# A change to a kernel

A Trainium2 kernel in raw Bass. Each change is traced through the code before it is run; then its result is given, and at the end why.

## The inputs

From the reference program:

~~~python
kernel_name = 'mk_vit_tower_d2_tok_img256_r4_8f6474'
~~~

The reference program's inputs, by name, type and shape:

~~~text
x: float32 [128, 1, 64, 1000]
L0_tok_weight: float32 [1600, 64]
L0_tok_bias: float32 [64]
L0_attn_Wq: float32 [64, 64]
L0_attn_Wk: float32 [64, 64]
L0_attn_Wv: float32 [64, 64]
L0_attn_Wo: float32 [64, 64]
L0_ffn_router_w1: float32 [64, 32]
L0_ffn_router_b1: float32 [32]
L0_ffn_router_w2: float32 [32, 6]
L0_ffn_router_b2: float32 [6]
L0_ffn_expert_w1: float32 [6, 64, 64]
L0_ffn_expert_b1: float32 [6, 64]
L0_ffn_expert_w2: float32 [6, 64, 64]
L0_ffn_expert_b2: float32 [6, 64]
L0_ffn_expert_w3: float32 [6, 64, 64]
L0_ffn_expert_b3: float32 [6, 64]
L1_attn_Wq_comp: float32 [64, 64]
L1_attn_Wkv_comp: float32 [64, 64]
L1_attn_Wqc: float32 [64, 48]
L1_attn_Wqr: float32 [64, 16]
L1_attn_Wkc: float32 [64, 48]
L1_attn_Wkr: float32 [64, 16]
L1_attn_Wv: float32 [64, 64]
L1_ffn_router_w: float32 [8, 64]
L1_ffn_w1: float32 [8, 64, 64]
L1_ffn_b1: float32 [8, 64]
L1_ffn_w2: float32 [8, 64, 64]
L1_ffn_b2: float32 [8, 64]
~~~

## The kernel

This version passes the check below. Parts that the changes do not touch are left out, as marked.

~~~python
from contextlib import ExitStack
import concourse.bass as bass
import numpy as np
from concourse import mybir
F32 = mybir.dt.float32
F32R = mybir.dt.float32r
BF16 = mybir.dt.bfloat16
ALU = mybir.AluOpType
ACT = mybir.ActivationFunctionType
AX_X = mybir.AxisListType.X
B = 128
R = 64
T = 1000
PW, SW = 25, 12
L = (T - PW) // SW + 1
D = 64
G = 8
NG = B // G
NPAIR = G // 2
HALF = NPAIR * L
E0, E1 = 6, 8
EP = 8
RH = 32
ROPE0 = 48
EPS = 1e-5
BIG = 1e30
CP = 32
NR = 3 * CP
UNIT = 16
NU = B // UNIT
# ... lines 31 to 36 stand in the diff
    count = np.maximum(l, 1).astype(np.float32)
    relu_mask = (l[:, None] <= l[None, :]).astype(np.float32) / count[None, :]
    causal_bias = np.where(l[None, :] <= l[:, None], 0.0, -BIG).astype(np.float32)
    half = (D - ROPE0) // 2
    theta = (np.float32(1.0) / np.power(np.float32(10000.0), np.arange(half, dtype=np.float32) / np.float32(half))).astype(np.float32)
    angle = (np.arange(L, dtype=np.float32)[:, None] * theta[None, :]).astype(np.float32)
    cos, sin = np.cos(angle).astype(np.float32), np.sin(angle).astype(np.float32)
    rope = np.zeros((2, 2, 2, D - ROPE0, L), np.float32)
    place = np.zeros((2, 2, 2, D - ROPE0, 2, D), np.float32)
    for r in range(D - ROPE0):
        rope[:, 0, :, r], rope[:, 1, :, r] = cos[:, r // 2], sin[:, r // 2]
        for s in (0, 1):
            place[:, 0, s, r, s, ROPE0 + r] = 1.0
            place[:, 1, s, r, s, ROPE0 + r + 1 - 2 * (r % 2)] = 1.0 - 2.0 * (r % 2)
    out = {
        "c_ident": np.eye(128, dtype=np.float32),
        "c_relu_mask": relu_mask,
# ... lines 54 to 69 left out
def in_groups(step, first=0):
    for g in range(first, NG):
        step(g)
def exists(g):
    return 0 <= g < NG
def wait(eng, sem, value):
    if value > 0:
        eng.wait_ge(sem, value)
# ... lines 78 to 80 left out
class Chain:
    def __init__(self, eng, sem):
        self.eng, self.sem, self.k = eng, sem, 0
# ... lines 84 to 86 left out
    def settle(self):
        if self.k:
            self.eng.wait_ge(self.sem, self.k)
# ... lines 90 to 94 left out
def slots(t, g):
    return t[:, g * G:g * G + G, :]
# ... lines 97 to 100 left out
def build(nc, A, out):
    with ExitStack() as ctx:
        def sb(name, shape, dt=F32):
            return ctx.enter_context(nc.sbuf_tensor(name, shape, dt))
        psum = ctx.enter_context(nc.psum_tensor("bank", [128, 8, 512], F32))
# ... lines 106 to 112 left out
        ident = sb("ident", [128, 128])
        ident16 = sb("ident16", [128, 128], BF16)
        def sem(name):
            return ctx.enter_context(nc.semaphore(name))
        attn = [relu_weights(nc, A, sb, sem, ident), rope_weights(nc, A, sb, sem, ident)]
# ... lines 118 to 123 left out
        with ExitStack() as inner:
            P = stage_patches(nc, A, inner, sem, banks, h, stats, ident, ident16, attn, moe, norm[0])
        Z = zeroed_tiles(sb, sem)
        R = stage_relu_attention(nc, ctx, sem, psum, h, stats, ident, attn, norm[0], norm[1], Z, P)
        with ExitStack() as inner:
            M = stage_moe(nc, inner, sem, psum, h, stats, ident, ident16, 0, moe[0], norm[1], norm[2], Z, R, None, moe[1])
            S = stage_rope_attention(nc, inner, sem, psum, h, stats, ident, attn[1], norm[2], norm[3], Z, M)
        with ExitStack() as inner:
            N = stage_moe(nc, inner, sem, psum, h, stats, ident, ident16, 1, moe[1], norm[3], None, Z, S, out, None)
        S.behind = N
        with nc.Block() as block:
            @block.sync
            def _(sp):
                P.sync(sp)
                N.sync(sp)
            @block.gpsimd
            def _(pool):
                for stage in (P, R, M, S, N):
                    stage.gpsimd(pool)
            @block.scalar
            def _(act):
                p, r, m, s, n = (stage.scalar(act) for stage in (P, R, M, S, N))
# ... lines 146 to 166 left out
            def _(pe):
                p, r, m, s, n = (stage.tensor(pe) for stage in (P, R, M, S, N))
# ... lines 169 to 208 left out
            def _(dve):
                p, r, m, s, n = (stage.vector(dve) for stage in (P, R, M, S, N))
# ... lines 211 to 234 left out
def zeroed_tiles(sb, sem):
    Z = Tiles()
    Z.v = [sb(f"v{p}", [128, NPAIR * 2 * D]) for p in range(4)]
    Z.pt = [sb(f"pt{p}", [128, G, L]) for p in (0, 1)]
    Z.cp = sb("cp", [L, 2 * G, 3, CP], BF16)
    Z.ct = [sb(f"ct{p}", [128, G, L], BF16) for p in (0, 1)]
    Z.rh = sb("rh", [2 * RH + 1, HALF])
    Z.pool_cleared, Z.dve_cleared = sem("z_pool_cleared"), sem("z_dve_cleared")
    return Z
def stage_patches(nc, A, stack, new_sem, banks, h, stats, ident, ident16, attn, moe, following):
    def sb(name, shape, dt=F32):
        return stack.enter_context(nc.sbuf_tensor(name, shape, dt))
    def sem(name):
        return new_sem(name)
    x = A["x"].rearrange("(k s) o r t -> (s o r) k t", s=2)
    image = [sb(f"image{p}", [128, NPAIR, T]) for p in range(3)]
    cols = [sb(f"cols{p}", [128, SW, UNIT // 2, NBLOCK]) for p in (0, 1)]
    weight = sb("tok_weight", [128, PW, D])
    bias = sb("tok_bias", [128, 1])
# ... lines 254 to 260 stand in the diff
    stored = sem("patches_stored")
    own = sem("patches_own")
    sum_bank = [banks[0:2], banks[2:4]]
    turn_bank = banks[4:6]
    w = A["L0_tok_weight"].rearrange("(r c) d -> r c d", c=PW)
    b1 = A["L0_tok_bias"].rearrange("(d a) -> d a", a=1)
    def sync(sp):
        def load(g):
            for q in (0, 1):
                sp.dma_start(image[g % 3][:, 2 * q:2 * q + 2, :], x[:, NPAIR * g + 2 * q:NPAIR * g + 2 * q + 2, :]).then_inc(loaded[g % 3][q], 16)
        for g in range(3):
            load(g)
        def step(g):
            if exists(g + 3):
                sp.wait_ge(parted, 2 * g + 2)
                load(g + 3)
        in_groups(step)
        for W in moe:
            W.load(sp)
    def gpsimd(pool):
        for W in (*attn, *moe):
            W.clear(pool)
        for f in range(AHEAD):
# ... lines 284 to 290 stand in the diff
        act.wait_ge(consts, 3 * 16)
        for u in range(NU):
            act.wait_ge(summed, u + 1)
            if u >= 2:
                act.wait_ge(turned, u - 1)
            for s in (0, 1):
                act.activation(fm[u % 2][s][:], sum_bank[u % 2][s][:, 0:HALF], ACT.Gelu, bias=bias[:]).then_inc(activated, 1)
            if u == 0:
                for W in attn:
                    W.load(act)
            yield
    def tensor(pe):
        pe.wait_ge(weights, 2 * 16)
        def turn(u):
            if u == 0:
                pe.wait_ge(consts, 3 * 16)
            if u >= 1:
                pe.wait_ge(stored, u)
            for s in (0, 1):
                pe.wait_ge(activated, 2 * u + 1 + s)
                for j in range(NPAIR):
                    mm = pe.transpose(turn_bank[s][0:L, 128 * j:128 * j + 128], fm[u % 2][s][:, L * j:L * j + L], ident[:])
            mm.then_inc(turned, 1)
        def window(u, c, s, t, j0, j1):
            m = c // SW
            return pe.matmul(sum_bank[u % 2][s][t * D:(t + 1) * D, L * j0:L * j1], weight[s * R:(s + 1) * R, c, :],
                             cols[u % 2][s * R:(s + 1) * R, c % SW, 2 * j0 + t:2 * j1:2, m:m + L],
# ... lines 318 to 329 stand in the diff
                    pe.wait_ge(activated, 2 * u - 2)
                for c in range(PW):
                    if u == NU - 1 and c == 9:
                        turn(u - 1)
                    if u == NU - 1 and c in (13, 18):
                        yield
                    for s in (0, 1):
                        for t in (0, 1):
                            mm = window(u, c, s, t, 0, NPAIR)
            mm.then_inc(summed, 1)
            if 1 <= u < NU - 1:
                turn(u - 1)
            if u in MULTIPLY_IN:
                k = MULTIPLY_IN.index(u)
                for i in (0, 1):
                    attn[i].multiply(pe, k, banks[6 + i])
            yield
        turn(NU - 1)
    def vector(dve):
        scale = following.scale(dve, 0)
        def part(g, q):
            u, k = g // 2, NPAIR * (g % 2) + 2 * q
            dve.wait_ge(loaded[g % 3][q], g // 3 * 16 + 16)
# ... lines 353 to 359 stand in the diff
            for s in (0, 1):
                ins = dve.tensor_copy(h[:, UNIT * u + s:UNIT * u + UNIT:2, :], turn_bank[s][0:L, :].rearrange("p (b d) -> p b d", d=D))
            ins.then_inc(stored, 1)
        def statistics(g):
            dve.wait_ge(stored, g // 2 + 1)
            for b in range(G):
                ins = dve.bn_stats(slot(stats, g, b), slot(h, g, b))
            ins.then_inc(following.counted, 1)
        for i in range(4):
            part(i // 2, i % 2)
        dve.wait_ge(consts, 3 * 16)
        dve.tensor_copy(ident16[:], ident[:]).then_inc(own, 1)
        for u in range(NU):
            if u + 1 < NU:
                for i in range(4):
                    part(2 * u + 2 + i // 2, i % 2)
            if u == NU - 2:
# ... lines 377 to 392 left out
    P = Tiles()
    P.sync, P.gpsimd, P.scalar, P.tensor, P.vector = sync, gpsimd, scalar, tensor, vector
    P.parted, P.activated, P.stored = parted, activated, stored
    return P
class LayerNorm:
# ... lines 398 to 413 left out
    def scale(self, dve, part):
        first, end = ((0,) + self.ends)[part:part + 2]
        cols = slice(G * first, G * end)
        even, odd = self.stats[:, cols, 1], self.stats[:, cols, 4]
        var, d, q = (self.tmp[:, i, cols] for i in range(3))
# ... lines 419 to 422 left out
        self.mark(dve.scalar_tensor_tensor(q, self.stats[:, cols, 2], EPS * D, self.stats[:, cols, 5], ALU.add, ALU.add))
        self.link(dve, dve.tensor_tensor(d, even, odd, ALU.subtract))
        yield
        self.mark(dve.scalar_tensor_tensor(self.mean[:, cols], d, -0.5, even, ALU.mult, ALU.add))
        self.link(dve, dve.scalar_tensor_tensor(var, d, float(n * n) / D / D, d, ALU.mult, ALU.mult))
        self.link(dve, dve.scalar_tensor_tensor(var, q, 1.0 / D, var, ALU.mult, ALU.add))
        yield
        self.link(dve, dve.tensor_scalar(d.bitcast(bits), var.bitcast(bits), 1, None, ALU.arith_shift_right))
        self.link(dve, dve.tensor_scalar(d.bitcast(bits), d.bitcast(bits), -1, 0x5F3759DF, ALU.mult, ALU.add))
# ... lines 432 to 435 left out
        self.link(dve, dve.scalar_tensor_tensor(q, q, -10.0 / 3, q, ALU.add, ALU.mult))
        self.link(dve, dve.scalar_tensor_tensor(d, q, 5.0, d, ALU.add, ALU.mult))
# ... lines 438 to 440 left out
        dve.scalar_tensor_tensor(self.rstd[:, cols], q, 1.5 * 0.375, d, ALU.add, ALU.mult).then_inc(self.scaled, 1)
# ... lines 442 to 447 left out
    def normalise(self, pool, g):
# ... lines 449 to 451 left out
        pool.tensor_tensor(self.centred[:], slots(self.h, g), mean.broadcast_to([L, G, D]), ALU.subtract).then_inc(self.shifted, 1)
        pool.wait_ge(self.shifted, g + 1)
        if self.halves:
            pool.tensor_tensor(self.rows(g).rearrange("p (j s) d -> p s j d", s=2), self.centred[:].rearrange("p (s j) d -> p s j d", s=2),
                               self.rstd[:, G * g:G * g + G].rearrange("p (s j) -> p s j", s=2).unsqueeze(3).broadcast_to([L, 2, NPAIR, D]),
# ... lines 457 to 459 left out
def relu_weights(nc, A, sb, sem, ident):
# ... lines 461 to 466 left out
    loaded, cleared, in_bank, placed = sem("ra_loaded"), sem("ra_cleared"), sem("ra_in_bank"), sem("ra_placed")
# ... lines 468 to 470 left out
    def load(eng):
        for i, n in enumerate(("L0_attn_Wq", "L0_attn_Wk", "L0_attn_Wv", "L0_attn_Wo")):
            eng.dma_start(raw[:, i, :], A[n]).then_inc(loaded, 16)
        eng.dma_start(W.mask[:], A["c_relu_mask"]).then_inc(loaded, 16)
    def multiply(pe, k, bank):
        if k == 0:
            pe.wait_ge(loaded, 5 * 16)
            for s in (0, 1):
                pe.matmul(bank[s * D:(s + 1) * D, s * D:(s + 1) * D], raw[:, 0, :], raw[:, 1, :], start=True, stop=True)
            pe.transpose(bank[0:D, 3 * D:4 * D], raw[:, 3, :], ident[0:D, 0:D]).then_inc(in_bank, 1)
        else:
            pe.wait_ge(placed, 3)
            for s in (0, 1):
                mm = pe.matmul(bank[s * D:(s + 1) * D, s * D:(s + 1) * D], raw[:, 2, :], wo_t[:], start=True, stop=True)
            mm.then_inc(in_bank, 1)
    def place(dve, k, bank):
        dve.wait_ge(cleared, 2)
        dve.wait_ge(in_bank, k + 1)
        for s in (0, 1):
            block = slice(s * D, (s + 1) * D)
            dve.tensor_copy((W.vo if k else W.qk)[block, block], bank[block, block]).then_inc(placed, 1)
        if k == 0:
            dve.tensor_copy(wo_t[:], bank[0:D, 3 * D:4 * D]).then_inc(placed, 1)
# ... lines 494 to 496 left out
def rope_weights(nc, A, sb, sem, ident):
# ... lines 498 to 505 left out
    loaded, cleared, in_bank, placed = sem("sa_loaded"), sem("sa_cleared"), sem("sa_in_bank"), sem("sa_placed")
    def clear(pool):
        pool.memset(W.w[:], 0.0).then_inc(cleared, 1)
    def load(eng):
        for i, n in enumerate(("L1_attn_Wq_comp", "L1_attn_Wkv_comp")):
            eng.dma_start(comp[:, i, :], A[n]).then_inc(loaded, 16)
        for i, n in enumerate(("L1_attn_Wqc", "L1_attn_Wkc")):
            eng.dma_start(heads[:, i, 0:ROPE0], A[n]).then_inc(loaded, 16)
        for i, n in enumerate(("L1_attn_Wqr", "L1_attn_Wkr")):
            eng.dma_start(heads[:, i, ROPE0:D], A[n]).then_inc(loaded, 16)
        eng.dma_start(heads[:, 2, :], A["L1_attn_Wv"]).then_inc(loaded, 16)
        eng.dma_start(W.rope[:], A["c_rope"]).then_inc(loaded, 16)
        eng.dma_start(W.place[:], A["c_place"]).then_inc(loaded, 16)
        eng.dma_start(W.bias[:], A["c_causal_bias"]).then_inc(loaded, 16)
    def multiply(pe, k, bank):
        if k == 0:
            pe.wait_ge(loaded, 10 * 16)
            for i in (0, 1):
                mm = pe.transpose(bank[0:D, D * i:D * i + D], comp[:, i, :], ident[0:D, 0:D])
            mm.then_inc(in_bank, 1)
        else:
            pe.wait_ge(placed, 1)
            for i in range(3):
                for s in (0, 1):
                    mm = pe.matmul(bank[s * D:(s + 1) * D, D * i:D * i + D], comp_t[:, min(i, 1), :], heads[:, i, :], start=True, stop=True)
            mm.then_inc(in_bank, 1)
    def place(dve, k, bank):
        dve.wait_ge(in_bank, k + 1)
        if k == 0:
            dve.tensor_copy(comp_t[:], bank[0:D, 0:2 * D].rearrange("p (i d) -> p i d", d=D)).then_inc(placed, 1)
            return
        dve.wait_ge(cleared, 1)
        for s in (0, 1):
            rows, cols = slice(s * D, (s + 1) * D), slice(s * D, (s + 1) * D)
            for i in (0, 1):
                dve.tensor_copy(W.w[rows, i, s * D:s * D + ROPE0], bank[rows, D * i:D * i + ROPE0]).then_inc(placed, 1)
                for a in (0, 1):
                    at = D * i + (2 * a + s) * (D - ROPE0)
                    dve.tensor_copy(W.w[rows, 2, at:at + D - ROPE0], bank[rows, D * i + ROPE0:D * i + D]).then_inc(placed, 1)
            dve.tensor_copy(W.w[rows, 3, cols], bank[rows, 2 * D:3 * D]).then_inc(placed, 1)
# ... lines 546 to 548 left out
def stage_relu_attention(nc, stack, new_sem, psum, h, stats, ident, weights, mine, following, Z, before):
    def sb(name, shape, dt=F32):
        return stack.enter_context(nc.sbuf_tensor(name, shape, dt))
    def sem(name):
        return new_sem("ra_" + name)
    xt = [sb(f"ra_xt{p}", [128, HALF]) for p in (0, 1)]
    q = [sb(f"ra_q{p}", [128, HALF]) for p in (0, 1)]
    W = weights[0]
# ... lines 557 to 569 left out
    added = sem("added")
    def gpsimd(pool):
        pool.wait_ge(before.parted, 4 * NU)
# ... lines 573 to 577 left out
        def step(f):
            wait(pool, x_turned, f - 2)
            mine.normalise(pool, f)
        for f in range(AHEAD, NG):
            step(f)
# ... lines 583 to 589 left out
    def scalar(act):
        def copy_x(g):
            act.wait_ge(x_turned, g + 1)
            act.activation(xt[g % 2][:], x_bank[:, 0:HALF], ACT.Copy).then_inc(x_ready, 1)
        def copy_qv(g):
            act.wait_ge(q_done, g + 1)
            wait(act, scored, g - 1)
            act.activation(q[g % 2][:], q_bank[:, 0:HALF], ACT.Copy).then_inc(q_ready, 1)
# ... lines 598 to 606 left out
        def step(g):
            if exists(g + 2):
                copy_x(g + 2)
            if exists(g + 1):
                copy_qv(g + 1)
        for g in range(NG):
            step(g)
            yield
    def tensor(pe):
        def turn(g):
# ... lines 617 to 620 left out
            for j in range(NPAIR):
                mm = pe.transpose(x_bank[:, L * j:L * j + L], mine.rows(g)[:, 2 * j:2 * j + 2, :], ident[0:L, 0:L])
            mm.then_inc(x_turned, 1)
        def project(g):
            if g == 0:
                for w in weights:
# ... lines 627 to 629 left out
            pe.matmul(q_bank[:, 0:HALF], W.qk[:], xt[g % 2][:], start=True, stop=True).then_inc(q_done, 1)
            wait(pe, v_ready, g)
            for j in range(NPAIR):
                mm = pe.matmul(v_bank[0:L, 128 * j:128 * j + 128], xt[g % 2][:, L * j:L * j + L], W.vo[:], start=True, stop=True)
            mm.then_inc(v_done, 1)
        def image(b):
            at = 128 * (b % NPAIR) + D * (b // NPAIR)
            return slice(at, at + D)
        def mix(g):
            pe.wait_ge(v_ready, g + 1)
            pe.wait_ge(weighed, g + 1)
            wait(pe, added, g - 1)
# ... lines 642 to 652 left out
        def score(g):
# ... lines 654 to 657 left out
            for j in range(NPAIR):
                at = slice(L * j, L * j + L)
                for s in (0, 1):
                    rows = slice(s * D, (s + 1) * D)
                    mm = pe.matmul(s_bank[:, NPAIR * s + j, :], xt[g % 2][rows, at], q[g % 2][rows, at], start=True, stop=True)
# ... lines 663 to 675 left out
    def vector(dve):
# ... lines 677 to 681 left out
        def add(g):
            dve.wait_ge(mixed, g + 1)
            dve.tensor_tensor(slots(h, g), o_bank[g % 2][0:L, :].rearrange("p (b d) -> p b d", d=D), slots(h, g), ALU.add).then_inc(added, 1)
        def statistics(g):
            dve.wait_ge(added, g + 1)
# ... lines 687 to 694 left out
        for g in range(NG):
# ... lines 696 to 699 left out
            if exists(g - 1):
                add(g - 1)
# ... lines 702 to 709 left out
        add(NG - 1)
    R = Tiles()
    R.gpsimd, R.scalar, R.tensor, R.vector = gpsimd, scalar, tensor, vector
    R.added = added
    return R
def stage_rope_attention(nc, stack, new_sem, psum, h, stats, ident, W, mine, following, Z, before):
    def sb(name, shape, dt=F32):
        return stack.enter_context(nc.sbuf_tensor(name, shape, dt))
    def sem(name):
        return new_sem("sa_" + name)
    w, rope, bias = W.w, W.rope, W.bias
    xt = [sb(f"sa_xt{p}", [128, HALF]) for p in (0, 1)]
    turned = sb("sa_turned", [128, NPAIR, L])
    qk = [sb(f"sa_qk{p}", [128, 2, HALF]) for p in (0, 1)]
# ... lines 724 to 732 left out
    qk_bank, p_bank = psum[:, 2:4, 0:HALF], psum[0:L, 4:6, 0:HALF]
# ... lines 734 to 754 left out
    added = sem("added")
    SCALE = float(D) ** -0.5
    S = Tiles()
    def gpsimd(pool):
        def step(f):
            wait(pool, x_turned, f - 2)
            mine.normalise(pool, f)
        in_groups(step, AHEAD)
# ... lines 763 to 765 left out
    def scalar(act):
        def copy_x(g):
            act.wait_ge(x_turned, g + 1)
            act.activation(xt[g % 2][:], xo_bank[:, 0:HALF], ACT.Copy).then_inc(x_ready, 1)
# ... lines 770 to 809 left out
    def tensor(pe):
        def turn(g):
# ... lines 812 to 814 left out
            for j in range(NPAIR):
                mm = pe.transpose(xo_bank[:, L * j:L * j + L], mine.rows(g)[:, 2 * j:2 * j + 2, :], ident[0:L, 0:L])
            mm.then_inc(x_turned, 1)
        def project(g):
            x = xt[g % 2][:]
# ... lines 820 to 824 left out
            pe.matmul(rv_bank[:, 0:HALF], w[:, 2, :], x, start=True, stop=True).then_inc(r_done, 1)
        def place(g):
            pe.wait_ge(r_turned, g + 1)
            for i in (0, 1):
                rows = slice(i * D, (i + 1) * D)
                mm = pe.matmul(qk_bank[:, i, :], W.place[rows, :], turned[rows].rearrange("p j l -> p (j l)"), start=False, stop=True)
            mm.then_inc(qk_done, 1)
        def project_v(g):
            pe.wait_ge(r_turned, g + 1)
            for j in range(NPAIR):
                mm = pe.matmul(rv_bank[0:L, 128 * j:128 * j + 128], xt[g % 2][:, L * j:L * j + L], w[:, 3, :], start=True, stop=True)
            mm.then_inc(v_done, 1)
        def score(g):
            pe.wait_ge(qk_ready, g + 1)
            wait(pe, biased, g)
            for j in range(NPAIR):
                at = slice(L * j, L * j + L)
                for s in (0, 1):
                    rows = slice(s * D, (s + 1) * D)
                    mm = pe.matmul(s_bank[:, NPAIR * s + j, :], qk[g % 2][rows, 0, at], qk[g % 2][rows, 1, at], start=True, stop=True)
            mm.then_inc(scored, 1)
        def turn_p(g):
            wait(pe, p_ready, g)
            pe.wait_ge(raised, G * g + G)
            if g == 0:
                pe.wait_ge(before.added, NG)
            for b in range(G):
                mm = pe.transpose(p_bank[:, b // NPAIR, L * (b % NPAIR):L * (b % NPAIR) + L], prob[g % 2][:, b, :], ident[0:L, 0:L])
            mm.then_inc(p_turned, 1)
        def image(b):
            at = 128 * (b % NPAIR) + D * (b // NPAIR)
            return slice(at, at + D)
# ... lines 857 to 901 left out
    def vector(dve):
        def rope_parts(g):
            dve.wait_ge(r_done, g + 1)
            wait(dve, qk_done, g)
            dve.tensor_tensor(turned[:], rv_bank[:, 0:HALF].rearrange("p (j l) -> p j l", l=L),
                              rope[:].unsqueeze(1).broadcast_to([128, NPAIR, L]), ALU.mult).then_inc(r_turned, 1)
        def mask(g):
            dve.wait_ge(scored, g + 1)
            wait(dve, raised, G * g - G)
            dve.tensor_tensor(masked[g % 2][:], s_bank, bias[:].unsqueeze(1).broadcast_to([L, G, L]), ALU.add).then_inc(biased, 1)
# ... lines 912 to 915 left out
        def add(g):
# ... lines 917 to 923 left out
            dve.tensor_tensor(slots(h, g), mixed_sb[:], slots(h, g), ALU.add).then_inc(added, 1)
# ... lines 925 to 928 left out
        def statistics(g):
            dve.wait_ge(added, g + 1)
# ... lines 931 to 937 left out
        for g in range(NG):
# ... lines 939 to 950 left out
            if exists(g - 1):
                add(g - 1)
# ... lines 953 to 961 left out
        add(NG - 1)
    S.gpsimd, S.scalar, S.tensor, S.vector = gpsimd, scalar, tensor, vector
    S.qk_ready, S.v_ready, S.biased, S.scaled, S.added = qk_ready, v_ready, biased, scaled, added
    return S
def moe_weights(nc, A, sb, sem, layer):
    last = layer == 1
    E = E1 if last else E0
# ... lines 969 to 990 left out
    W.loaded, W.cleared, W.prepared = sem(tag + "loaded"), sem(tag + "cleared"), sem(tag + "prepared")
# ... lines 992 to 997 left out
    def load(eng):
        def get(dst, src):
            W.n_loads += 1
            eng.dma_start(dst, src).then_inc(W.loaded, 16)
        w_in, b_in = A["L1_ffn_w1" if last else "L0_ffn_expert_w1"], A["L1_ffn_b1" if last else "L0_ffn_expert_b1"]
        w_out, b_out = A["L1_ffn_w2" if last else "L0_ffn_expert_w3"], A["L1_ffn_b2" if last else "L0_ffn_expert_b3"]
        eng.wait_ge(W.cleared, len(zeroed))
# ... lines 1005 to 1027 left out
    def prepare(dve):
# ... lines 1029 to 1034 left out
        dve.wait_ge(W.loaded, W.n_loads * 16)
        link(dve.tensor_copy(W.sel[:], W.sel_raw[:]))
        yield
        for j in range(3):
            src = W.bo_raw if j == 0 else W.bo_rest
            link(dve.tensor_copy(W.bo_part[:], src[:]))
            if j == 0:
                link(dve.tensor_scalar(W.bo_sum[:], W.bo_part[:], W.part[:, j:j + 1], None, ALU.mult))
            else:
                link(dve.scalar_tensor_tensor(W.bo_sum[:], W.bo_part[:], W.part[:, j:j + 1], W.bo_sum[:], ALU.mult, ALU.add))
            if j < 2:
                link(dve.tensor_tensor(W.bo_rest[:], src[:], W.bo_part[:], ALU.subtract))
# ... lines 1047 to 1051 left out
def stage_moe(nc, stack, new_sem, psum, h, stats, ident, ident16, layer, W, mine, following, Z, before, out, later):
    last = layer == 1
    E = E1 if last else E0
    NP = E // 2
    LAST = NP - 1
    FRONT = 4
# ... lines 1058 to 1075 left out
    def sem(name):
        return new_sem(f"m{layer}_{name}")
    xt = [sb(f"xt{p}", [128, HALF]) for p in range(FRONT + 2)]
    h1 = [sb(f"h1_{n}", [128, 2, HALF]) for n in range(RING)]
    h2 = None if last else [sb(f"h2_{n}", [128, 2, HALF]) for n in range(RING)]
    hm = [sb(f"hm{k}", [128, 2, HALF]) for k in range(NP)]
    osb = sb("osb", [128, HALF])
# ... lines 1083 to 1089 left out
    fin = [sb(f"fin{p}", [L, G, D]) for p in (0, 1)] if last else None
    if last:
        back, front, h1_bank, cb_bank = psum[:, 0, :], psum[:, 1, :], psum[:, 2:4, 0:HALF], psum[:, 6:8, 0:HALF]
        o_banks = [psum[:, 4, 0:HALF], psum[:, 5, 0:HALF]]
    else:
        h1_bank, cb_bank, h2_bank = psum[:, 0:2, 0:HALF], psum[:, 2:4, 0:HALF], psum[:, 6:8, 0:HALF]
        front = back = psum[:, 4, :]
# ... lines 1097 to 1099 left out
    def turn_bank(f):
        return psum[:, (0, 2, 3, 2, 0)[f], :] if last and f <= FRONT else front
# ... lines 1102 to 1105 left out
    r_ready = sem("r_ready")
    routed = sem("routed")
    lg_read = sem("lg_read")
    exp_a, exp_in, exp_b = sem("exp_a"), sem("exp_in"), sem("exp_b")
    cw_ready, rest_ready, rounded = sem("cw_ready"), sem("rest_ready"), sem("rounded")
    cp_ready = sem("cp_ready")
    c_turned = sem("c_turned")
    c_ready = sem("c_ready")
    h1_done, h1_ready = sem("h1_done"), sem("h1_ready")
    h2_done, h2_ready = sem("h2_done"), sem("h2_ready")
    cb_done = sem("cb_done")
    hm_ready = sem("hm_ready")
    o_pairs = sem("o_pairs")
    o_done = sem("o_done")
    o_even = sem("o_even")
    o_ready = sem("o_ready")
    o_turned = sem("o_turned")
# ... lines 1123 to 1137 stand in the diff
            if last and f > FRONT + 1:
                pool.wait_ge(hm_ready, NP * (f - FRONT - 2) + 1)
            mine.normalise(pool, f)
        in_groups(step, AHEAD)
        if following is not None:
            pool.wait_ge(normed, NG)
            for f in range(AHEAD):
                following.normalise(pool, f)
    def scalar(act):
        def copy_x(f):
            act.wait_ge(x_turned, f + 1)
            if last:
                wait(act, o_ready, f - FRONT - 1)
            else:
                wait(act, h1_done, (f - FRONT - 1) * NP)
            act.activation(xt[f % len(xt)][:], turn_bank(f)[:, 0:HALF], ACT.Copy).then_inc(x_ready, 1)
        def router_hidden(f):
# ... lines 1155 to 1158 left out
            act.activation(rh[0:2 * RH, :], front[0:2 * RH, 0:HALF], ACT.Relu, bias=W.br1[:]).then_inc(r_ready, 1)
# ... lines 1160 to 1176 left out
        def combine(g):
            act.wait_ge(c_turned, g + 1)
            wait(act, o_done, g - 1)
            act.activation(ct[g % 2][0:NR, :, :], back[0:NR, 0:G * L // 2].bitcast(BF16).rearrange("p (b l) -> p b l", l=L),
# ... lines 1181 to 1193 left out
        def output(g):
            act.wait_ge(o_done, g + 1)
            wait(act, o_turned, g)
            act.activation(osb[:], o_bank[:, 0:HALF], ACT.Copy).then_inc(o_ready, 1)
# ... lines 1198 to 1216 left out
        for g in range(NG):
            f = g + FRONT
            for k in range(NP):
# ... lines 1220 to 1229 left out
                if not last:
                    if k == 0:
                        if exists(f):
                            copy_x(f)
                        if exists(g - 1):
                            output(g - 1)
                        if exists(f):
                            router_hidden(f)
                    if (g % 2, k) == (1, 2) and exists(f):
                        exponents((g + 3) // 2)
                if (g % 2, k) == SECOND and exists(g + 2):
                    weight_of_second(g // 2 + 1)
                if k == COMBINE and exists(g + 1):
                    combine(g + 1)
                if last:
                    if k == 0 and g and exists(f):
# ... lines 1246 to 1252 stand in the diff
        def turn(f):
            pe.wait_ge(normed, f + 1)
            if last and f <= FRONT:
                if f in (0, FRONT):
                    pe.wait_ge(before.scaled, NG if f else NG - 4)
                elif f < 3:
                    pe.wait_ge(before.qk_ready, NG)
                else:
                    pe.wait_ge(x_ready, 2)
            elif last or f < FRONT:
                wait(pe, lg_read, f)
            else:
                pe.wait_ge(c_ready, f - FRONT + 1)
            for j in range(NPAIR):
                mm = pe.transpose(turn_bank(f)[:, L * j:L * j + L], mine.rows(f)[:, 2 * j:2 * j + 2, :], ident[0:L, 0:L])
            mm.then_inc(x_turned, 1)
        def router(f):
            pe.wait_ge(x_ready, f + 1)
            pe.matmul(front[0:2 * RH, 0:HALF], W.wr[:], xt[f % len(xt)][:], start=True, stop=True).then_inc(r_done, 1)
        def logits(f):
# ... lines 1273 to 1275 left out
            for j in range(NPAIR):
                o = front[0:L, 2 * EP * j:2 * EP * j + 2 * EP]
                if last:
                    mm = pe.matmul(o, xt[f % len(xt)][:, L * j:L * j + L], W.wr[:], start=True, stop=True)
# ... lines 1280 to 1282 left out
        def turn_combine(g):
            pe.wait_ge(cp_ready, g // 2 + 1)
            if g >= 2:
                pe.wait_ge(added, g - 1)
# ... lines 1287 to 1290 left out
            for b in range(G):
                mm = pe.transpose(back[0:NR, b * L // 2:(b + 1) * L // 2].bitcast(BF16),
                                  cp[:, G * (g % 2) + b].rearrange("p i c -> p (i c)"), ident16[0:L, 0:L])
            mm.then_inc(c_turned, 1)
        def layer1(g, k):
            n = g * NP + k
            wait(pe, h1_ready, n)
            for s in (0, 1):
                rows = slice(s * D, (s + 1) * D)
                for e in (0, 1):
                    mm = pe.matmul(h1_bank[e * D:(e + 1) * D, s, :], W.w1[rows, 2 * k + e, :], xt[g % len(xt)][rows, :], start=True, stop=True)
            mm.then_inc(h1_done, 1)
        def spread(g, k):
# ... lines 1304 to 1306 left out
            for s in (0, 1):
                rows = slice(s * D, (s + 1) * D)
# ... lines 1309 to 1312 left out
        def layer2(g, k):
# ... lines 1314 to 1316 left out
            for s in (0, 1):
                for e in (0, 1):
                    rows, at = slice(e * D, (e + 1) * D), (e + s) % 2
                    mm = pe.matmul(h2_bank[at * D:(at + 1) * D, s, :], W.w2[rows, k, :], h1[n % RING][rows, s, :], start=True, stop=True)
            mm.then_inc(h2_done, 1)
        def sum_pair(g, k):
            pe.wait_ge(hm_ready, g * NP + k + 1)
            if k == 0:
                wait(pe, o_ready, g)
                if g == 0 and not last:
                    pe.wait_ge(before.added, NG)
            for s in (0, 1):
                cols = slice(s * D, (s + 1) * D)
                if last:
                    for e in (0, 1):
                        rows = slice(e * D, (e + 1) * D)
                        mm = pe.matmul(o_banks[e][cols, :], W.wo[rows, 0, k, :], hm[k][rows, s, :], start=(k == 0), stop=False)
                else:
                    mm = pe.matmul(o_bank[cols, 0:HALF], W.wo[:, s, k, :], hm[k][:, s, :], start=(k == 0), stop=False)
            mm.then_inc(o_pairs, 1)
        def finish_sum(g):
            for s in (0, 1):
                cols = slice(s * D, (s + 1) * D)
                if last:
                    for e in (0, 1):
                        rows = slice(e * D, (e + 1) * D)
                        mm = pe.matmul(o_banks[e][cols, :], W.bo[rows, :], ct[g % 2][rows, s:G:2, :], start=False, stop=True)
                else:
                    mm = pe.matmul(o_bank[cols, 0:HALF], W.bo[0:NR, :], ct[g % 2][0:NR, s:G:2, :], start=False, stop=True)
            mm.then_inc(o_done, 1)
        def turn_output(g):
            pe.wait_ge(o_ready, g + 1)
            if not last and exists(g + 1 + FRONT):
                pe.wait_ge(lg_read, g + 2 + FRONT)
            else:
                pe.wait_ge(c_ready, min(g + 2, NG))
# ... lines 1353 to 1359 stand in the diff
            turn(0)
            yield
            turn(1)
            yield
            pe.wait_ge(before.v_ready, NG)
            logits(0)
            yield
            turn(2)
            logits(1)
            yield
            logits(2)
            turn(3)
            yield
            logits(3)
            pe.wait_ge(x_ready, FRONT)
            layer1(0, 0)
            yield
# ... lines 1377 to 1387 left out
        def pair_before(g, k, step):
            if k:
                step(g, k - 1)
            elif exists(g - 1):
                step(g - 1, LAST)
        def step0(g):
            f = g + FRONT
            for k in range(NP):
# ... lines 1396 to 1400 left out
                if (g, k) == (0, 0):
                    pe.wait_ge(before.added, NG - 1)
# ... lines 1403 to 1455 left out
    def vector(dve):
# ... lines 1457 to 1460 left out
        def take_logits(f):
            dve.wait_ge(routed, f + 1)
            bank = front[0:L, 0:G * EP].rearrange("p (b e) -> p b e", e=EP)[:, :, 0:E]
            here = lg[f // 2 % 2][:, G * (f % 2):G * (f % 2) + G, :]
            if last:
                dve.tensor_copy(here, bank).then_inc(lg_read, 1)
                return
            ch(dve.tensor_reduce(top[:, f % 2, :], bank, AX_X, ALU.max))
            dve.tensor_tensor(here, bank, wide(top[:, f % 2, :], G), ALU.subtract).then_inc(lg_read, 1)
        def split(n, i):
            at = slice(i * EP, i * EP + E)
# ... lines 1472 to 1489 left out
        def route_last(n, r):
            src = lg[n % 2]
            second = small[:, 2, :]
            ch.settle()
            if r == 0:
                dve.wait_ge(lg_read, 2 * n + 2)
                ch(dve.tensor_reduce(small[:, 0, :], src[:], AX_X, ALU.max))
                ch.mark(dve.tensor_tensor(src[:], src[:], wide(small[:, 0, :]), ALU.subtract))
            if r == 1:
                ch.mark(dve.scalar_tensor_tensor(idx[:], src[:], 0.0, firsts, ALU.is_ge, ALU.mult))
            if r == 2:
# ... lines 1501 to 1503 left out
                ch(dve.scalar_tensor_tensor(rest[:], s1[:], -BIG, src[:], ALU.mult, ALU.add))
# ... lines 1505 to 1512 left out
            if r == 5:
                dve.wait_ge(exp_b, n + 1)
                ch.mark(dve.tensor_scalar(small[:, 6, :], small[:, 3, :], 0.5, 0.5, ALU.mult, ALU.add))
                ch(dve.tensor_scalar(small[:, 7, :], small[:, 3, :], -0.5, 0.5, ALU.mult, ALU.add))
                ch.mark(dve.tensor_tensor(s1[:], s1[:], wide(small[:, 6, :]), ALU.mult))
                ch(dve.tensor_tensor(s2[:], s2[:], wide(small[:, 7, :]), ALU.mult))
                dve.tensor_tensor(cw[:], s1[:], s2[:], ALU.add).then_inc(cw_ready, 1)
# ... lines 1520 to 1522 left out
        def route(n, k):
            second = small[:, 2, :]
            ch.settle()
            if k == 0:
                dve.wait_ge(lg_read, 2 * n + 2)
                dve.wait_ge(exp_a, n + 1)
                ch.mark(dve.tensor_reduce(small[:, 5, :], ev[:], AX_X, ALU.add))
# ... lines 1530 to 1532 left out
            if k == 1:
                ch.mark(dve.reciprocal(small[:, 6, :], small[:, 5, :]))
                ch(dve.scalar_tensor_tensor(rest[:], s1[:], -4.0, ev[:], ALU.mult, ALU.add))
                ch(dve.tensor_reduce(second, rest[:], AX_X, ALU.max))
                dve.scalar_tensor_tensor(small[:, 3, :], second, -1.0, small[:, 6, :], ALU.add, ALU.mult).then_inc(exp_in, 1)
# ... lines 1538 to 1542 left out
            if k == 3:
                dve.wait_ge(exp_b, n + 1)
                ch(dve.tensor_scalar(small[:, 5, :], small[:, 4, :], 1.0, None, ALU.add))
                ch(dve.reciprocal(small[:, 6, :], small[:, 5, :]))
                ch.mark(dve.tensor_tensor(small[:, 7, :], small[:, 4, :], small[:, 6, :], ALU.mult))
            if k == 4:
                ch.mark(dve.tensor_tensor(s1[:], s1[:], wide(small[:, 6, :]), ALU.mult))
                ch(dve.tensor_tensor(s2[:], s2[:], wide(small[:, 7, :]), ALU.mult))
                ch.mark(dve.tensor_tensor(cw[:], s1[:], s2[:], ALU.add))
            if k >= 5:
                split(n, k - 5)
        def weigh(g, k):
            n = g * NP + k
            dve.wait_ge(cb_done, n + 1)
            dve.wait_ge(h1_ready if last else h2_ready, n + 1)
            wait(dve, o_pairs, n + 1 - NP)
            src = h1 if last else h2
            dve.tensor_tensor(hm[k][:], cb_bank, src[n % RING][:], ALU.mult).then_inc(hm_ready, 1)
        def output(g):
            dve.wait_ge(o_done, g + 1)
            wait(dve, o_turned, g)
# ... lines 1564 to 1569 stand in the diff
                dve.wait_ge(sent[g % 2], g // 2 * 16)
            dst = fin[g % 2][:] if last else slots(h, g)
            dve.tensor_tensor(dst, back[0:L, :].rearrange("p (b d) -> p b d", d=D), slots(h, g), ALU.add).then_inc(added, 1)
        def statistics(g):
            dve.wait_ge(added, g + 1)
            for b in range(G):
                ins = dve.bn_stats(slot(stats, g, b), slot(h, g, b))
            ins.then_inc(following.counted, 1)
        def count(g):
            dve.wait_ge(before.added, g + 1)
            mine.count(dve, g)
        prepare = None if last else later.prepare(dve)
        scale_mine = [mine.scale(dve, part) for part in (1, 2)]
        scale_next = [] if last else [following.scale(dve, part) for part in (0, 1)]
        take_logits(0)
        yield
        take_logits(1)
# ... lines 1587 to 1618 left out
        def step(g):
            f = g + FRONT
            for k in range(NP):
                if k == 1 and last and exists(g - 1):
                    output(g - 1)
                if k == (2 if last else 1) and exists(f):
                    take_logits(f)
                if k == 3 and exists(g - 1) and last:
                    residual(g - 1)
                for r in (FIRST_ROUTE if g == 0 else ROUTE).get((g % 2, k), ()):
                    if exists(2 * pair_of(g, r)):
                        (route_last if last else route)(pair_of(g, r), r)
                if not last and g % 2 == 1 and k and exists(g - 4 + k):
                    statistics(g - 4 + k)
                if k == 1 and exists(g - 1) and not last:
                    residual(g - 1)
                if (g, k) in PREPARE:
                    go(prepare, 1)
                for part, pieces in enumerate(SCALE_MINE):
                    go(scale_mine[part], pieces.get((g, k), 0))
                for part, pieces in enumerate(SCALE_NEXT):
                    go(scale_next[part], pieces.get((g, k), 0))
                weigh(g, k)
                if (g, k) in COUNT:
# ... lines 1643 to 1653 stand in the diff
    return M
_INS = [
    "x", "L0_tok_weight", "L0_tok_bias", "L0_attn_Wq", "L0_attn_Wk", "L0_attn_Wv", "L0_attn_Wo",
    "L0_ffn_router_w1", "L0_ffn_router_b1", "L0_ffn_router_w2", "L0_ffn_router_b2",
    "L0_ffn_expert_w1", "L0_ffn_expert_b1", "L0_ffn_expert_w2", "L0_ffn_expert_b2", "L0_ffn_expert_w3", "L0_ffn_expert_b3",
    "L1_attn_Wq_comp", "L1_attn_Wkv_comp", "L1_attn_Wqc", "L1_attn_Wqr", "L1_attn_Wkc", "L1_attn_Wkr", "L1_attn_Wv",
    "L1_ffn_router_w", "L1_ffn_w1", "L1_ffn_b1", "L1_ffn_w2", "L1_ffn_b2",
]
def kernel(**inputs):
    import concourse.bacc as _bacc
    from concourse.bass_utils import run_bass_kernel_spmd as _run
    nc = _bacc.Bacc("TRN2", target_bir_lowering=False, num_devices=1)
    arrays, A = {}, {}
    for name in _INS:
        a = np.ascontiguousarray(inputs[name])
        arrays[f"in_{name}_dram"] = a
        A[name] = nc.dram_tensor(f"in_{name}_dram", a.shape, mybir.dt.from_np(a.dtype), kind="ExternalInput").ap()
# ... lines 1671 to 1677 left out
~~~

## The check

Each version is built for the chip and then run in the instruction-level simulator with its race detector on. The run must end, and the outputs must be finite and agree with the reference within bounds. A version can fail by a data race, a semaphore race, a deadlock, NaN or inf, wrong values, a read of memory that it has not written, or a refusal by the build. The simulator fills memory that was never written with NaN and refuses most reads of bytes that still belong to an earlier tile.

## Change 1, to the kernel above

~~~diff
--- before.py
+++ after.py
@@ -31,6 +31,7 @@
 NBLOCK = L + (PW - 1) // SW
 MULTIPLY_IN, SCALE_IN = (2, 3), (4, 5)
 RING = 3
+FIRST = 9
 AHEAD = 3
 def constants():
     l = np.arange(L)
@@ -254,7 +255,8 @@
     fm = [[sb(f"tok_fm{p}{s}", [128, HALF]) for s in (0, 1)] for p in (0, 1)]
     loaded = [[sem(f"image_loaded{p}{q}") for q in (0, 1)] for p in range(3)]
     weights, consts = sem("weights_loaded"), sem("consts_loaded")
-    parted = sem("image_parted")
+    parted, half_parted = sem("image_parted"), sem("image_half_parted")
+    later_weights = sem("later_weights_loaded")
     summed = sem("patches_summed")
     activated = sem("patches_activated")
     turned = sem("patches_turned")
@@ -284,7 +286,10 @@
             following.normalise(pool, f)
     def scalar(act):
         for s in (0, 1):
-            act.dma_start(weight[s * R:(s + 1) * R, :, :], w).then_inc(weights, 16)
+            act.dma_start(weight[s * R:(s + 1) * R, 0:FIRST, :], w[:, 0:FIRST, :]).then_inc(weights, 16)
+        act.wait_ge(loaded[0][0], 16)
+        for s in (0, 1):
+            act.dma_start(weight[s * R:(s + 1) * R, FIRST:PW, :], w[:, FIRST:PW, :]).then_inc(later_weights, 16)
         for s in (0, 1):
             act.dma_start(bias[s * D:(s + 1) * D, :], b1).then_inc(consts, 16)
         act.dma_start(ident[:], A["c_ident"]).then_inc(consts, 16)
@@ -318,12 +323,16 @@
                              start=(c == 0), stop=(c == PW - 1))
         for u in range(NU):
             if u == 0:
-                for j in (0, 2):
-                    pe.wait_ge(parted, j + 2)
+                for j0, j1 in ((0, 1), (1, NPAIR)):
+                    pe.wait_ge(parted if j0 else half_parted, NPAIR if j0 else 1)
                     for c in range(PW):
+                        if j0 == 0 and c == SW // 2:
+                            pe.wait_ge(parted, 1)
+                        if j0 == 0 and c == FIRST:
+                            pe.wait_ge(later_weights, 2 * 16)
                         for s in (0, 1):
                             for t in (0, 1):
-                                mm = window(u, c, s, t, j, j + 2)
+                                mm = window(u, c, s, t, j0, j1)
             else:
                 pe.wait_ge(parted, 4 * u + 4)
                 if u >= 2:
@@ -353,7 +362,12 @@
             if u >= 2:
                 dve.wait_ge(summed, u - 1)
             src, dst = image[g % 3][:, 2 * q:2 * q + 2, :], cols[u % 2][:, :, k:k + 2, :]
-            dve.tensor_copy(dst[:, :, :, 0:NBLOCK - 1], src[:, :, 0:(NBLOCK - 1) * SW].rearrange("p k (m c) -> p c k m", c=SW))
+            blocks = src[:, :, 0:(NBLOCK - 1) * SW].rearrange("p k (m c) -> p c k m", c=SW)
+            if g == 0 and q == 0:
+                dve.tensor_copy(dst[:, 0:SW // 2, :, 0:NBLOCK - 1], blocks[:, 0:SW // 2]).then_inc(half_parted, 1)
+                dve.tensor_copy(dst[:, SW // 2:SW, :, 0:NBLOCK - 1], blocks[:, SW // 2:SW])
+            else:
+                dve.tensor_copy(dst[:, :, :, 0:NBLOCK - 1], blocks)
             dve.tensor_copy(dst[:, 0, :, NBLOCK - 1:NBLOCK], src[:, :, (NBLOCK - 1) * SW:(NBLOCK - 1) * SW + 1]).then_inc(parted, 1)
         def store(u):
             dve.wait_ge(turned, u + 1)
@@ -1123,15 +1137,19 @@
     added = sem("added")
     chain = sem("chain")
     sent = [sem(f"sent{p}") for p in (0, 1)] if last else None
+    def store_half(eng, i):
+        b = G * (NG - 1) + NPAIR * i
+        eng.dma_start(out.rearrange("b l d -> l b d")[:, b:b + NPAIR, :], fin[1][:, NPAIR * i:NPAIR * (i + 1), :]).then_inc(sent[1], 16)
     def sync(sp):
         if last:
             dst = out.rearrange("b l d -> l b d")
-            def step(g):
+            for g in range(NG - 1):
                 sp.wait_ge(added, g + 1)
                 sp.dma_start(dst[:, G * g:G * g + G, :], fin[g % 2][:]).then_inc(sent[g % 2], 16)
-            in_groups(step)
+            sp.wait_ge(added, NG)
+            store_half(sp, 0)
             for p in (0, 1):
-                sp.wait_ge(sent[p], NG // 2 * 16)
+                sp.wait_ge(sent[p], (NG // 2 + p) * 16)
     def gpsimd(pool):
         def step(f):
             wait(pool, x_turned, f - 2)
@@ -1246,7 +1264,10 @@
                         copy_x(f)
                     if g % 2 and k < 3 and exists(g + 1):
                         round_part((g + 1) // 2, k)
-        if not last:
+        if last:
+            act.wait_ge(added, NG + 1)
+            store_half(act, 1)
+        else:
             yield
             output(NG - 1)
     def tensor(pe):
@@ -1353,7 +1374,13 @@
             if g == NG - 1:
                 pe.wait_ge(added, g)
             for j in range(NPAIR):
-                mm = pe.transpose(back[0:L, 128 * j:128 * j + 128], osb[:, L * j:L * j + L], ident[:])
+                bank = back
+                if last and g == NG - 1 and j >= 2:
+                    bank = front
+                    if j == 2:
+                        mm.then_inc(o_turned, 1)
+                        pe.wait_ge(o_ready, NG + 1)
+                mm = pe.transpose(bank[0:L, 128 * j:128 * j + 128], osb[:, L * j:L * j + L], ident[:])
             mm.then_inc(o_turned, 1)
         pe.wait_ge(prepared, W.n_prepared)
         if last:
@@ -1564,6 +1591,19 @@
             dve.tensor_tensor(osb[:], o_banks[0], xt[g % len(xt)][:], ALU.add).then_inc(o_even, 1)
             dve.wait_ge(o_even, g + 1)
             dve.tensor_tensor(osb[:], o_banks[1], osb[:], ALU.add).then_inc(o_ready, 1)
+        def output_half(i):
+            g, cols = NG - 1, slice(i * HALF // 2, (i + 1) * HALF // 2)
+            dve.wait_ge(o_done, g + 1)
+            wait(dve, o_turned, g)
+            dve.tensor_tensor(osb[:, cols], o_banks[0][:, cols], xt[g % len(xt)][:, cols], ALU.add).then_inc(o_even, 1)
+            dve.wait_ge(o_even, g + 1 + i)
+            dve.tensor_tensor(osb[:, cols], o_banks[1][:, cols], osb[:, cols], ALU.add).then_inc(o_ready, 1)
+        def residual_half(i):
+            g, images = NG - 1, slice(NPAIR * i, NPAIR * (i + 1))
+            dve.wait_ge(o_turned, g + 1 + i)
+            dve.wait_ge(sent[1], g // 2 * 16)
+            dve.tensor_tensor(fin[1][:, images, :], (front if i else back)[0:L, 256 * i:256 * (i + 1)].rearrange("p (b d) -> p b d", d=D), slots(h, g)[:, images, :],
+                              ALU.add).then_inc(added, 1)
         def residual(g):
             dve.wait_ge(o_turned, g + 1)
             if last and g >= 2:
@@ -1643,11 +1683,14 @@
                     count(COUNT[g, k])
         in_groups(step)
         if last:
-            output(NG - 1)
+            for i in (0, 1):
+                output_half(i)
+            for i in (0, 1):
+                residual_half(i)
         else:
             statistics(NG - 2)
             yield
-        residual(NG - 1)
+            residual(NG - 1)
     M = Tiles()
     M.sync, M.gpsimd, M.scalar, M.tensor, M.vector = sync, gpsimd, scalar, tensor, vector
     M.added, M.x_ready = added, x_ready
~~~

### Trace

1. The hunks in order:
 - Constant `FIRST = 9`.
 - Patches: new semaphores `half_parted` and `later_weights`.
 - Scalar: the `tok_weight` load is split at tap 9, with a wait on `loaded[0][0]` between the two parts.
 - Tensor, `u == 0`: pairs (0,1) and (1,4) replace (0,2) and (2,4), with waits at taps 6 and 9.
 - Vector `part`: the first image copy is split in two over `c`.
 - MoE: `store_half`, and sync's last store and final counts (`sent`, `added`, `fin[1]`).
 - MoE scalar tail: a wait on `added` and a DMA.
 - `turn_output`: pairs 2 and 3 of the last group go to `front`.
 - `output_half` and `residual_half`, then their calls in place of `output(NG - 1)` and `residual(NG - 1)`.

2. Constants: T=1000, PW=25, SW=12 give L=82 and NBLOCK=82+2=84. G=8, NG=16, NPAIR=4, HALF=328, UNIT=16, NU=8. The copied blocks span 83*12=996 samples; block 83 is copied for c=0 only.

3. Weights. Both halves `s` of taps 0..8 add 16 each to `weights`, and `pe.wait_ge(weights, 2 * 16)` needs both complete. Taps 9..24 add 32 to `later_weights`. The PE waits for 32 at `c == FIRST` in the first pair's loop, before the first `window` that reads `weight[..., 9, :]`. Every later matmul follows on the same engine. The two DMAs write disjoint bytes, so taps 0..8 may be read while the rest lands. Between them they cover all 25 taps.

4. Can `act.wait_ge(loaded[0][0], 16)` be met by the wrong increment? `load(0)` q=0 gives 16. The next increment of that semaphore is `load(3)`, which sync issues only after `parted` >= 2. DVE reaches that count only after its own wait for the full 16. The second DMA therefore cannot supply part of the first sixteen. Sync issues loads 0 to 2 without any wait, so ACT cannot stick there either. The constants are only issued later: DVE asks for them after four `part` calls, which do not depend on ACT.

5. Split copy. For g=0, q=0, `dst` is `cols[0][:, :, 0:2, :]`. `blocks` is [128, 12, 2, 83], and each half is [128, 6, 2, 83] on both sides, with three free dims as before. The first half increments `half_parted`. The second has no increment, and the block-83 copy behind it on DVE increments `parted`. The Trainium skill states that the VectorE queue is strict FIFO and that the next op does not start until the pipe empties. Its stated exception lets an op that is not held start earlier, so is the middle copy covered? The count sits on the last of a run of DVE copies, and the skill gives one in-order pipeline per engine; a later op entering that pipe does not finish ahead of the earlier. `store` has the same shape, with two copies and one increment.

6. First trips of the PE.
 - Pair (0,1): t=0 selects index 0:2:2 and t=1 selects 1:2:2, one image each, k=0 and 1, both written by part (0,0). Taps 0..5 have m=0 and read c 0..5, blocks 0..81, all inside the first half. `half_parted` 1 covers them.
 - At c=6 the wait `parted` >= 1 covers c 6..11 and then block 83, which tap 24 reads (m=2, blocks 2..83).
 - Pair range (1,4): k=2..7 come from parts (0,1), (1,0), (1,1), and `parted` >= 4 covers them.
 `parted` still gets one increment per part, so the counts 2g+2, 4u+4 and 4*NU stand.

7. Does the second `start` spoil the first pair's sums? The Trainium skill's PSUM page says that `first_mm` clears bits over the whole bank and written quadrants, not data. All 25 taps of pair 0 precede the start of columns 82:328, and nothing adds to columns 0:82 afterwards. t=0 and t=1 occupy different quadrants, and s picks a different bank. Output widths of 82 and 246 match the moving operands 1x82 and 3x82. `summed` follows the last matmul. No value is lost.

8. `output_half`, g=15. Entry counts are `o_even`=15, `o_ready`=15 and `o_turned` at 15 once the PE has turned group 14.
 - i=0 raises `o_even` to 16, waits 16, then raises `o_ready` to 16.
 - i=1 raises `o_even` to 17, waits 17, then raises `o_ready` to 17.
 Columns are 0:164 and 164:328, which are pairs 0,1 and 2,3. Each instruction has one PSUM input. xt index 15%6=3 is written by no later group. Overwriting `osb` is guarded by `wait(dve, o_turned, 15)`.

9. `turn_output(15)`. It waits `o_ready` >= 16, `c_ready` >= 16 and `added` >= 15, the last meaning residual 14 has read `back`. j=0,1 write `back` columns 0:256 and read osb 0:164, while DVE may be writing osb 164:328: disjoint. At j=2, `mm` is j=1's transpose and takes one increment (`o_turned` 16). The PE then waits for `o_ready` 17. j=2,3 write `front` columns 256:512, and the last gives 17. Non-last stages keep `back` for every pair.

10. Is `front` (bank 1) still in use by then? Its users are turns and logits. The last DVE reader, `take_logits(15)`, is at g=11 on DVE, well before `output_half(1)`, whose increment the PE waits for. The last ACT reader, `copy_x(15)`, precedes `x_ready` 16. The lines of `logits` that should wait for it are left out, but PE cannot legitimately multiply `xt` of f=15 without it, and it does so many groups earlier. While the PE writes bank 1, DVE reads bank 0 or banks 4 and 5. No bank is shared.

11. `residual_half`: i=0 waits `o_turned` 16 and reads `back` 0:256; i=1 waits 17 and reads `front` 256:512. Column 128j+64s+d is image 2j+s, so the images are 0..3 and 4..7, matching `slots(h, g)[:, images, :]`. `sent[1]` >= 7*16 means stores 1,3,...,13, seven in number. `store_half(sp, 0)` can add only after `added` 16, which is behind DVE's first wait for 112, so no stray increment satisfies it.

12. Stores. `added` is 15 from residuals 0..14, then 16 and 17. Sync waits 16 and ACT 17, each naming its own half of `fin[1]`. DVE writes half 1 while sync reads half 0: disjoint. Images start at b=120 and 124. Final counts: `sent[0]` gets 8 stores (0,2,...,14) = 8*16; `sent[1]` gets 7+2 = 9*16, equal to (8+1)*16. Both issuers are HWDGE, and the full multiple is awaited.

13. Is there a cycle at the tail? DVE's `output_half(0)` and `(1)` need `o_done` 16 and `o_turned` 15, not the last turn. The PE then gets 17; DVE gets 16 and 17 of `o_turned`; sync and ACT follow. ACT's new wait stands after its whole group loop. The driver lines that exhaust the generators are left out; the old vector tail already lay behind the loop in the same manner. The moved `residual(NG - 1)` keeps its place after the non-last yield.

14. No fault was found. The riskiest new access is the PE's write of `front` in the last turn, closed by `pe.wait_ge(o_ready, NG + 1)` behind DVE's earlier logits reads. Next is the half-copied `cols` read, closed by `half_parted` and the tap-6 wait. What remains open is unseen driver code and index handling in the builder. The forecast is a pass.

Verdict before the run: it passes the check (chance of passing: 88 in 100).

### Result

The version passed the check. It also gave the right result on a Trainium2 chip.

## Why change 1 passed

A near version failed with a semaphore race:

~~~text
SemaphoreRace: PE (I-2015) waits for semaphore $140 weights_loaded >= 32, which can be met by Activation (I-603) (incremented it to 16), Activation (I-604) (incremented it to 32) and also by Activation (I-606) (incremented it to 48), Activation (I-607) (incremented it to 64): on hardware the wait may pass after either.
~~~

From that version to this one:

~~~diff
--- before.py
+++ after.py
@@ -257,4 +257,5 @@
     weights, consts = sem("weights_loaded"), sem("consts_loaded")
     parted, half_parted = sem("image_parted"), sem("image_half_parted")
+    later_weights = sem("later_weights_loaded")
     summed = sem("patches_summed")
     activated = sem("patches_activated")
@@ -289,5 +290,5 @@
         act.wait_ge(loaded[0][0], 16)
         for s in (0, 1):
-            act.dma_start(weight[s * R:(s + 1) * R, FIRST:PW, :], w[:, FIRST:PW, :]).then_inc(weights, 16)
+            act.dma_start(weight[s * R:(s + 1) * R, FIRST:PW, :], w[:, FIRST:PW, :]).then_inc(later_weights, 16)
         for s in (0, 1):
             act.dma_start(bias[s * D:(s + 1) * D, :], b1).then_inc(consts, 16)
@@ -329,5 +330,5 @@
                             pe.wait_ge(parted, 1)
                         if j0 == 0 and c == FIRST:
-                            pe.wait_ge(weights, 4 * 16)
+                            pe.wait_ge(later_weights, 2 * 16)
                         for s in (0, 1):
                             for t in (0, 1):
@@ -1374,8 +1375,11 @@
                 pe.wait_ge(added, g)
             for j in range(NPAIR):
-                if last and g == NG - 1 and j == 2:
-                    mm.then_inc(o_turned, 1)
-                    pe.wait_ge(o_ready, NG + 1)
-                mm = pe.transpose(back[0:L, 128 * j:128 * j + 128], osb[:, L * j:L * j + L], ident[:])
+                bank = back
+                if last and g == NG - 1 and j >= 2:
+                    bank = front
+                    if j == 2:
+                        mm.then_inc(o_turned, 1)
+                        pe.wait_ge(o_ready, NG + 1)
+                mm = pe.transpose(bank[0:L, 128 * j:128 * j + 128], osb[:, L * j:L * j + L], ident[:])
             mm.then_inc(o_turned, 1)
         pe.wait_ge(prepared, W.n_prepared)
@@ -1599,5 +1603,5 @@
             dve.wait_ge(o_turned, g + 1 + i)
             dve.wait_ge(sent[1], g // 2 * 16)
-            dve.tensor_tensor(fin[1][:, images, :], back[0:L, 256 * i:256 * (i + 1)].rearrange("p (b d) -> p b d", d=D), slots(h, g)[:, images, :],
+            dve.tensor_tensor(fin[1][:, images, :], (front if i else back)[0:L, 256 * i:256 * (i + 1)].rearrange("p (b d) -> p b d", d=D), slots(h, g)[:, images, :],
                               ALU.add).then_inc(added, 1)
         def residual(g):
~~~

The easiest place to break was the first weight wait. `pe.wait_ge(weights, 2 * 16)` needs exactly the two loads of `0:FIRST`. Those are the only increments of `weights`, so 32 is reachable only when both are complete. The `FIRST:PW` loads count on `later_weights`, awaited at `c == FIRST`.

The near version put all four loads on `weights`. Its message says `>= 32` could be met by I-603 and I-604, and also by I-606 and I-607. `act.wait_ge(loaded[0][0], 16)` orders the later pair behind an image load, not behind the first two weight loads. The rule comes from the message. The DMA skill page agrees: engines post increments separately, a DMA's completion is not FIFO per issuing engine, and loads sharing a semaphore can fill each other's count. The PE could then read taps 0..8 before they land.

The near version also kept pairs 2 and 3 in `back`. The PE would write that bank after `o_ready` 17 while `residual_half(0)` could read it after `o_turned` 16. That is a likely bank conflict, not reported, since the run stopped at the semaphore race. The passing version uses `front` (bank 1), which by then has no reader until `o_turned` 17.

The trace in hindsight. The forecast was right. Step 3 decided it: `weights` totals 32 and `later_weights` gates tap 9. The step did not say what sharing one semaphore would break. Steps 9 and 10 closed the bank question.

Step 10 is false in "DVE reads bank 0 or banks 4 and 5": the PE writes bank 1 only after `o_ready` 17, when DVE has finished with banks 4 and 5, so only bank 0 remains.

Step 5 inferred in-order completion of the DVE copies. Step 10 guessed at left-out lines of `logits`, and step 13 rested on unseen driver lines. The result settles these doubts for the race detector and the build; the chip run shows right values only.

To carry over. When one DMA load is split so that its first part can be used early, give each part its own semaphore unless the later part is issued only after the earlier one's full count. When a bank's evacuation is split as well, check that the next write goes to a different bank or waits for the whole evacuation.
